# A change to a kernel

A Trainium2 kernel in Tile. Each change is traced through the code before it is run; then its result is given, and at the end why.

## The kernel

This version passes the check below. Parts that the changes do not touch are left out, as marked.

~~~python
from contextlib import ExitStack
import concourse.bass as bass
import concourse.tile as tile
from concourse import mybir
from concourse._compat import with_exitstack
from concourse.masks import make_identity
F32 = mybir.dt.float32
BF16 = mybir.dt.bfloat16
U16 = mybir.dt.uint16
FP8 = mybir.dt.float8e5
I32 = mybir.dt.int32
U32 = mybir.dt.uint32
AF = mybir.ActivationFunctionType
ALU = mybir.AluOpType
AX = mybir.AxisListType
PSUM = bass.MemoryType.PSUM
DRAM = bass.MemoryType.DRAM
P = 128
BANK = 512
# ... lines 20 to 25 left out
SLOTS = 24
CAPS = (21, 13, 12, 11, 11, 10, 10, 9, 9, 9, 8, 8, 8, 7, 7, 6, 6, 6, 5, 5, 4, 2)
TABLE = (("kk", 32), ("lane", 128), ("part", 1), ("lt", 128), ("ident", 128))
def table():
    import numpy as np
    p = np.arange(P)[:, None]
    cols = {
        "kk": np.broadcast_to(np.arange(32), (P, 32)),
        "lane": np.broadcast_to(np.arange(P), (P, P)),
        "part": p,
        "lt": p < np.arange(P),
        "ident": p == np.arange(P),
    }
    return np.concatenate([cols[n].astype(np.float32) for n, _ in TABLE], axis=1)
@with_exitstack
def sparse_path(
    ctx: ExitStack,
    tc: tile.TileContext,
    x: bass.AP,
    adj: bass.AP,
    adjT: bass.AP,
    w0: bass.AP,
    a0: bass.AP,
    w1T: bass.AP,
    b1: bass.AP,
    w2: bass.AP,
    a2: bass.AP,
    msgT: bass.AP,
    msg_b: bass.AP,
    updT: bass.AP,
    upd_b: bass.AP,
    ln_w: bass.AP,
    ln_b: bass.AP,
# ... lines 59 to 64 stand in the diff
):
    nc = tc.nc
    N, D = x.shape
    NB = -(-N // P)
    NF = N // P
    NP = NB * P
# ... lines 71 to 79 stand in the diff
        return slice(b * P, (b + 1) * P)
    const = ctx.enter_context(tc.tile_pool(name="s_const", bufs=1))
    small = ctx.enter_context(tc.tile_pool(name="s_small", bufs=3))
    dram = ctx.enter_context(tc.tile_pool(name="s_dram", bufs=1, space=DRAM))
    W_ = 2 * D + 2 * HEADS + 2
    XD = const.tile([P, NB, W_], F32, name="XD")
    X = XD[:, :, :D]
    XP = XD[:, :, D : W_ - 2]
    H = XP[:, :, :D]
    DD = XD[:, :, W_ - 2 :]
    nc.gpsimd.memset(X[:, NF:, :], 0.0)
    for k in (slice(0, NF // 2), slice(NF // 2, NF)):
# ... lines 92 to 94 left out
    nc.sync.dma_start(X[: rows(NF), NF, :], x[NF * P :, :])
    TAB = const.tile([P, sum(w for _, w in TABLE)], F32, name="TAB")
    nc.scalar.dma_start(TAB, consts)
    part, at = {}, 0
    for name, w in TABLE:
        part[name] = TAB[:, at : at + w]
        at += w
    ident = part["ident"]
    def load_row(q, t, src):
        q.dma_start(t, src.partition_broadcast(P))
# ... lines 105 to 119 left out
    for h in range(HEADS):
        k = slice(h * HD, (h + 1) * HD)
# ... lines 122 to 132 left out
    for i, src in enumerate((msg_b, msg_b, upd_b)):
        nc.gpsimd.dma_start(BIAS[:1, i * D : (i + 1) * D], src.partition_broadcast(1))
# ... lines 135 to 139 left out
    nc.gpsimd.tensor_copy(LT, part["lt"])
    ONES = const.tile([P, P], F32, name="ONES")
    nc.vector.memset(ONES, 1.0)
    LANE = const.tile([P, P], BF16, name="LANE")
    nc.gpsimd.tensor_copy(LANE, part["lane"])
    SUM = const.tile([P, NB], F32, name="SUM")
    HALF = const.tile([P, NB], F32, name="HALF")
    nc.gpsimd.memset(HALF, -0.5)
    FL = const.tile([P, 8], F32, name="FL")
    nc.gpsimd.memset(FL, 0.0)
    V = const.tile([P, NB, SLOTS], F32, name="V")
    nc.gpsimd.memset(V, 0.0)
    LIDX = const.tile([P, NB, SLOTS], U32, name="LIDX")
    PERM = const.tile([P, NB], U32, name="PERM")
    PERMF = const.tile([P, NB], F32, name="PERMF")
    RANK = const.tile([P, NB], U32, name="RANK")
    V_, S_, T_, G_ = nc.vector, nc.scalar, nc.tensor, nc.gpsimd
    newest = {}
    def pinned(i):
        e = i.ins.engine
        if e in newest:
            tc.add_manual_dep(
                i.ins, newest[e].name,
                mybir.DependencyInfo(mybir.DependencyClass.NoSync, mybir.DependencyReason.DATA),
                reason="order",
            )
        newest[e] = i.ins
        return i
    def rsqrt(dst, v, shape, tag, keep=lambda i: i):
        y = small.tile(shape, F32, name=f"rs_y{tag}")
        t = small.tile(shape, F32, name=f"rs_t{tag}")
# ... lines 171 to 173 left out
        for step in range(3):
            keep(nc.vector.scalar_tensor_tensor(t, y, -0.5, y, ALU.mult, ALU.mult))
            keep(nc.vector.tensor_tensor(t, t, v, ALU.mult))
            to = dst if step == 2 else y
            keep(nc.vector.scalar_tensor_tensor(to, t, 1.5, y, ALU.add, ALU.mult))
    def norm_sums(bs):
        n = len(bs)
        mean = small.tile([P, n], F32, name=f"ln_a{n}")
        low = small.tile([P, n], F32, name=f"ln_b{n}")
        var = small.tile([P, n], F32, name=f"ln_v{n}")
        rstd = small.tile([P, n], F32, name=f"ln_r{n}")
        away = small.tile([P, n], F32, name=f"ln_m{n}")
        pinned(G_.tensor_scalar(mean, SUM[:, bs[0] : bs[-1] + 1], -1.0 / D, None, ALU.mult))
        pinned(G_.tensor_scalar(low, mean, float(D) ** -0.5, None, ALU.mult))
        def squares():
            for i, b in enumerate(bs):
                junk = small.tile([P, D], F32, name="squares")
                pinned(S_.activation(
                    junk, X[:, b, :], AF.Square, bias=low[:, i : i + 1], scale=float(D) ** -0.5,
                    accum_out=var[:, i : i + 1],
                ))
            pinned(G_.tensor_scalar(var, var, LN_EPS, None, ALU.add))
            pinned(G_.tensor_tensor(rstd, var, HALF[:, :n], ALU.pow))
            pinned(G_.tensor_tensor(away, mean, rstd, ALU.mult))
        def norm():
            for i, b in enumerate(bs):
                pinned(S_.activation(
                    X[:, b, :], X[:, b, :], AF.Identity, bias=away[:, i : i + 1],
                    scale=rstd[:, i : i + 1],
                ))
        return squares, norm
    def groups(n):
        return [range(b, min(b + n, NB)) for b in range(0, NB, n)]
    def transposed(blocks, ps, name="tr_ps"):
        t = ps.tile([P, BANK], F32, name=name)
        for i, b in enumerate(blocks):
            nc.tensor.transpose(t[:, blk(i)], b, ident)
# ... lines 211 to 230 stand in the diff
        nc.vector.tensor_tensor(rest, src, dst[:, :, 0], ALU.subtract)
# ... lines 232 to 238 stand in the diff
        tc.tile_pool(name="s1_ps", bufs=2, space=PSUM) as ps,
        tc.tile_pool(name="s1_w", bufs=1, space=PSUM) as pw,
    ):
        TOP = one.tile([P, NB, NP], FP8, name="TOP")
        nc.vector.memset(TOP.bitcast(F32)[:, :, N // 4 :], 0.0)
        nc.vector.memset(TOP.bitcast(F32)[:, NF, : N // 4], 0.0)
        for bs in groups(4):
            for k in (bs[: NF - bs[0]], bs[NF - bs[0] :]):
                if len(k):
                    r = rows(k[0])
                    nc.sync.dma_start(
# ... lines 250 to 258 stand in the diff
            n = len(bs)
            g = slice(bs[0], bs[-1] + 1)
            xt = transposed([X[:, b, :] for b in bs], ps)
            t = ps.tile([P, 4, D], F32, name="hw_ps")
            for i, b in enumerate(bs):
                nc.tensor.matmul(t[:, i, :], xt[:, blk(i)], W0, start=True, stop=True)
            nc.scalar.copy(H[:, g, :], t[:, :n, :])
            for i, b in enumerate(bs):
                junk = sb.tile([P, D], F32, name="junk")
                nc.vector.scalar_tensor_tensor(
                    junk, t[:, i, :], 1.0, A1, ALU.mult, ALU.mult, accum_out=U[:, b : b + 1]
                )
            parts(UW[:, g, :], U[:, g], sb, n)
        def patterns(bs):
            for jb in bs:
                m = TOP[:, jb, :].bitcast(U16)[:, : N // 2]
                nc.vector.tensor_scalar(m, m, 0x2020, None, ALU.bitwise_and)
                for ib in range(NB):
                    nc.tensor.matmul(
                        ws[:, ib, :], TOP[:, jb, blk(ib)], UW[:, jb, :],
                        start=jb == 0 and ib == 0, stop=jb == NB - 1,
# ... lines 280 to 282 left out
        features(todo[0])
        for i, bs in enumerate(todo):
            if i + 1 < len(todo):
                features(todo[i + 1])
            patterns(bs)
        t = ps.tile([P, BANK], F32, name="tr_ps")
        nc.tensor.transpose(t[:, :P], W2[:, :D], ident)
        w2t = sb.tile([P, D], F32, name="w2t")
        nc.scalar.copy(w2t, t[:, :P])
        t = ps.tile([P, 4, D], F32, name="hw_ps")
        nc.tensor.matmul(t[:, 0, : 2 * HEADS], w2t, AJI, start=True, stop=True)
        nc.scalar.copy(W2[:, D:], t[:, 0, : 2 * HEADS])
# ... lines 295 to 297 left out
        nc.vector.tensor_reduce(e, ACC[:, :, 0:3], AX.X, ALU.add)
        nc.vector.scalar_tensor_tensor(e, e, ALPHA, e, ALU.mult, ALU.max)
        ends = one.tile([P, 2], F32, name="ends")
        nc.vector.tensor_reduce(ends[:, 0:1], e, AX.X, ALU.max)
        nc.vector.tensor_reduce(ends[:, 1:2], e, AX.X, ALU.min)
        nc.vector.tensor_scalar(ends[:, 1:2], ends[:, 1:2], -1.0, None, ALU.mult)
        t = ps.tile([P, BANK], F32, name="tr_ps")
        nc.tensor.transpose(t[:2, :P], ends, ident)
        top = one.tile([2, 1], F32, name="top")
        nc.vector.tensor_reduce(top, t[:2, :P], AX.X, ALU.max)
        two = one.tile([2, 2], F32, name="two")
        nc.vector.tensor_scalar(two, ident[:2, :2], top, None, ALU.mult)
        t = ps.tile([P, 4, D], F32, name="hw_ps")[:, 0, :2]
        nc.tensor.matmul(t, ONES[:2, :], two, start=True, stop=True)
        neg = one.tile([P, 2], F32, name="neg")
        nc.vector.tensor_scalar(neg, t, -1.0, None, ALU.mult)
        nc.scalar.activation(f, e, AF.Exp, bias=neg[:, 0:1])
        parts(F4, f, one, NB)
        span = one.tile([P, 2], F32, name="span")
        nc.vector.tensor_tensor(span[:, 0:1], neg[:, 0:1], neg[:, 1:2], ALU.add)
        nc.vector.tensor_scalar(FL[:, 0:1], span[:, 0:1], -60.0, None, ALU.is_lt)
        nc.vector.tensor_tensor(span[:, 1:2], neg[:, 0:1], neg[:, 1:2], ALU.min)
# ... lines 320 to 326 stand in the diff
            t = room[i][:, at[i] : at[i] + words]
            at[i] += words
            return t if dtype == F32 else t.bitcast(dtype)[:, :n]
        def table_of(t, k):
            return t.rearrange("p (b k) -> p b k", k=k)
        def compare(t, shape, a, b):
            nc.vector.tensor_tensor(
                t, a.unsqueeze(2).to_broadcast(shape), b.unsqueeze(1).to_broadcast(shape),
                ALU.is_equal,
            )
        deg = space(0, NB, F32)
        nc.vector.tensor_scalar(deg, ACC[:, :, 3], K - 1.0, 0.0, ALU.min, ALU.max)
        shape = [P, NB, K]
        oh = table_of(space(0, NB * K, BF16), K)
        compare(oh, shape, deg, part["kk"])
        before = table_of(space(0, (NB + 1) * K, BF16), K)
# ... lines 343 to 345 left out
        longer = [space(0, 2 * K, F32) for _ in range(2)]
# ... lines 347 to 349 left out
        for i, s in enumerate((1, 2, 4, 8, 16)):
# ... lines 351 to 354 left out
        t = ps.tile([P, BANK], F32, name="q_ps")[:, :K]
        nc.tensor.matmul(t, ONES, longer[1][:, :K], start=True, stop=False)
        nc.tensor.matmul(t, LT, all_, start=False, stop=True)
        base = space(0, K, F32)
        nc.vector.tensor_copy(base, t)
        place = table_of(space(0, NB * K, F32), K)
        nc.vector.tensor_tensor(
            place, before[:, :NB, :], base.unsqueeze(1).to_broadcast(shape), ALU.add
# ... lines 363 to 365 left out
        nc.vector.tensor_reduce(rank, place, AX.X, ALU.add)
        ri = space(0, NB, F32).bitcast(I32)
        nc.vector.tensor_copy(ri, rank)
        nc.vector.tensor_copy(RANK, rank)
        hi = space(0, NB, F32).bitcast(I32)
        nc.vector.tensor_scalar(hi, ri, 7, None, ALU.logical_shift_right)
        nc.vector.tensor_scalar(ri, ri, P - 1, None, ALU.bitwise_and)
        hif = space(0, NB, F32)
        nc.vector.tensor_copy(hif, hi)
        lof = space(0, NB, F32)
        nc.vector.tensor_copy(lof, ri)
        A = table_of(space(1, NB * P, BF16), P)
        for b in range(NB):
            nc.vector.tensor_scalar(A[:, b, :], LANE, lof[:, b : b + 1], None, ALU.is_equal)
        shape = [P, NB, NB]
        on = table_of(space(1, NB * NB, BF16), NB)
        compare(on, shape, hif, part["kk"][:, :NB])
        B = space(1, 2 * NB * NB, BF16).rearrange("p (b a k) -> p b a k", a=2, k=NB)
        nc.vector.tensor_tensor(
            B[:, :, 0, :], on, part["kk"][:, :NB].unsqueeze(2).to_broadcast(shape), ALU.mult
        )
        nc.vector.tensor_scalar(B[:, :, 1, :], on, part["part"], None, ALU.mult)
        t = ps.tile([P, BANK], F32, name="q_ps")[:, : 2 * NB]
        for b in range(NB):
            nc.tensor.matmul(
                t, A[:, b, :], B[:, b, :, :].rearrange("p a b -> p (a b)"),
                start=b == 0, stop=b == NB - 1,
            )
# ... lines 394 to 420 stand in the diff
        def firsts(bs):
            g = slice(bs[0], bs[-1] + 1)
            j = small.tile([P, NB], F32, name="jf")[:, g]
            up = small.tile([P, NB], F32, name="up")[:, g]
# ... lines 425 to 435 stand in the diff
                pinned(nc.vector.max(V[:, b, 0:8], t))
                yield 1.0
            else:
                c = junk.tile([P, 16 * 8], F32, name="cand")[:, : 8 * pieces]
                for k in range(pieces):
                    at = slice((N - 1) * k // pieces, (N - 1) * (k + 1) // pieces)
                    pinned(nc.vector.max(c[:, 8 * k : 8 * k + 8], t[:, at]))
                for k in range(rounds):
                    o = V[:, b, 8 * k : 8 * k + 8]
                    pinned(nc.vector.max(o, c))
                    if k < rounds - 1:
                        pinned(nc.vector.match_replace(c, o, c, -1.0))
                yield 1.0 + 0.1 * rounds
# ... lines 449 to 465 stand in the diff
        tc.tile_pool(name="l_z", bufs=1, space=PSUM) as pz,
        tc.tile_pool(name="l_t", bufs=2, space=PSUM) as pt,
    ):
        short = junk.tile([P, BANK], F32, name="short")
        nc.gpsimd.memset(short, 0.0)
        signs = [junk.tile([P, 3 * BANK], BF16, name=f"sign{i}") for i in range(2)]
        passes = entries(nat, junk)
        due = [0.0]
        def search(n):
            due[0] += n
            while due[0] > 0.0:
                done = next(passes, None)
                if done is None:
                    break
                due[0] -= done
        def scaled(jb):
            pinned(S_.activation(H[:, jb, :], H[:, jb, :], AF.Copy, scale=f[:, jb : jb + 1]))
        def finish(layer, bs, sT):
            n = len(bs)
            g = slice(bs[0], bs[-1] + 1)
            o = pt.tile([P, BANK], F32, name="o_ps")
            for j in range(n):
                pinned(T_.transpose(o[:, blk(j)], sT[:, blk(j)], ident))
            yield
# ... lines 490 to 497 stand in the diff
                    X[:, b, :], y[:, j, :] if layer else o[:, blk(j)],
                    1.0 if layer else RZ[:, b : b + 1], X[:, b, :], ALU.mult, ALU.add,
                    accum_out=SUM[:, b : b + 1],
                ))
            squares, norm = norm_sums(bs)
            yield
            yield
            squares()
            yield
            yield
            norm()
            yield
            o = pt.tile([P, BANK], F32, name="o_ps")
            for j, b in enumerate(bs):
                pinned(T_.transpose(o[:, blk(j)], X[:, b, :], ident))
            yield
            xt = small.tile([P, BANK], F32, name="xt")
            pinned(S_.copy(xt[:, : n * P], o[:, : n * P]))
            yield
            if layer:
                K = D + 2 * HEADS
                ts = []
                for k in range(0, n, 2):
                    m = min(2, n - k)
                    t = pt.tile([P, BANK], F32, name="q_ps")[:, : 2 * K]
                    ts.append((k, m, t.rearrange("p (b k) -> p b k", k=K)))
                    for i in range(m):
                        pinned(T_.matmul(
                            ts[-1][2][:, i, :], xt[:, blk(k + i)], W2, start=True, stop=True
                        ))
                yield
                for k, m, t in ts:
                    b = bs[0] + k
# ... lines 531 to 537 stand in the diff
                for b in bs:
                    i = G_.indirect_dma_start(
                        TS, bass.IndirectOffsetOnAxis(ap=RANK[:, b : b + 1], axis=0),
                        XD[:, b, :], None,
                    )
                    tc.declare_no_dep(i.ins, group="TS", reason="each row has a place of its own")
                    tc.add_to_no_dep_group("TS", i.ins)
            else:
                t = pt.tile([P, BANK], F32, name="q_ps").rearrange("p (b k) -> p b k", k=D)
                for i in range(n):
# ... lines 548 to 596 stand in the diff
            def step():
                for s in list(drain):
# ... lines 599 to 667 stand in the diff
                sums = RZ[:, g]
                nb = len(blocks)
                pinned(V_.tensor_copy(CNT[:, g], z[:, :nb, 3]))
                pinned(V_.tensor_reduce(sums, z[:, :nb, 0:3], AX.X, ALU.add))
# ... lines 672 to 689 stand in the diff
    OWN = late.tile([P, NB, W_], F32, name="OWN")
    X3 = late.tile([P, NB, D], F32, name="X3")
    with (
        tc.tile_pool(name="l2", bufs=1) as one,
        tc.tile_pool(name="l2b", bufs=2) as sb,
        tc.tile_pool(name="l2_ps", bufs=2, space=PSUM) as ps,
    ):
        sets = (range(0, 6), range(6, 12), range(12, 18), range(18, NB))
        gas = {}
        for k, bs in enumerate(sets):
            ga = gas[k] = one.tile([P, len(bs), D + HEADS], F32, name=f"ga{k}")
            for i, b in enumerate(bs):
                pinned(G_.indirect_dma_start(
                    ga[:, i, :], None, TA, bass.IndirectOffsetOnAxis(ap=LIDX[:, b, 0:1], axis=0)
                ))
        for k, bs in enumerate(sets):
# ... lines 706 to 716 left out
        pinned(V_.tensor_tensor(
            up, j, PERMF.unsqueeze(2).to_broadcast([P, NB, SLOTS - 1]), ALU.is_ge
# ... lines 719 to 722 left out
        pinned(V_.tensor_scalar(C, ident, 1.0 / D, None, ALU.subtract))
        t = ps.tile([P, BANK], F32, name="tr_ps")
        pinned(T_.matmul(t[:, :D], C, WD, start=True, stop=True))
        pinned(S_.copy(WC, t[:, :D]))
        AM = one.tile([P, NB, 2], F32, name="AM")
        pinned(V_.tensor_scalar(AM[:, :, 1], V[:, :, 0], 1.0, MASK, ALU.subtract, ALU.mult))
        E = one.tile([P, NB, 2, HEADS], F32, name="E")
        mid = [None] * len(sets)
        def scaled_scores(k, i):
            g = slice(sets[k][0], sets[k][-1] + 1)
            e = E[:, g, i, :]
            pinned(V_.scalar_tensor_tensor(
                e, e, HSCALE, AM[:, g, i].unsqueeze(2).to_broadcast([P, len(sets[k]), HEADS]),
                ALU.mult, ALU.add,
            ))
        def own_scores(k):
            g = slice(sets[k][0], sets[k][-1] + 1)
# ... lines 740 to 745 left out
        def shares(k):
            n = len(sets[k])
            g = slice(sets[k][0], sets[k][-1] + 1)
# ... lines 749 to 753 left out
            pinned(V_.tensor_tensor(
                e, e, top.unsqueeze(2).to_broadcast([P, n, 2, HEADS]), ALU.subtract
            ))
            p = sb.tile([P, 6, 2, HEADS], F32, name="p", bufs=3)[:, :n]
            pinned(S_.activation(p, e, AF.Exp))
# ... lines 759 to 761 left out
        def rows2(k):
            bs = sets[k]
            n = len(bs)
            g = slice(bs[0], bs[-1] + 1)
# ... lines 766 to 771 left out
            pinned(V_.tensor_tensor(
                vh, vh, top.unsqueeze(3).to_broadcast([P, n, HEADS, HD]), ALU.mult
# ... lines 774 to 776 left out
            for lo in range(0, n, 4):
                some = bs[lo : lo + 4]
                t = ps.tile([P, BANK], F32, name="tr_ps")
                for i, b in enumerate(some):
                    pinned(T_.transpose(t[:, blk(i)], XO[:, b, :], ident))
                ts.append((lo, len(some), t))
            t = sb.tile([P, 4, 6], F32, name="sums", bufs=4)[:, :, :n]
            pinned(V_.tensor_reduce(t[:, 0], XO[:, g], AX.X, ALU.add))
# ... lines 785 to 787 left out
        def squares(k):
            bs = sets[k]
            ts, t = mid[k]
            for i, b in enumerate(bs):
                junk = small.tile([P, D], F32, name="squares")
                pinned(S_.activation(
                    junk, XO[:, b, :], AF.Square, bias=t[:, 1, i : i + 1], scale=float(D) ** -0.5,
# ... lines 795 to 797 left out
            for lo, m, tr in ts:
                xt = small.tile([P, BANK], F32, name="xt")
                pinned(S_.copy(xt[:, : m * P], tr[:, : m * P]))
                z = ps.tile([P, 4, D], F32, name="d_ps", bufs=4)
                for i in range(m):
                    pinned(T_.matmul(z[:, i, :], xt[:, blk(i)], WC, start=True, stop=True))
                zs.append((lo, m, z))
            mid[k] = zs, t
        def roots(k):
# ... lines 807 to 809 left out
            rsqrt(t[:, 3], t[:, 2], [P, n], f"2_{n}", pinned)
            pinned(V_.tensor_tensor(t[:, 0], t[:, 0], t[:, 3], ALU.mult))
        def rows3(k):
# ... lines 813 to 815 left out
            for lo, m, z in zs:
                for i in range(m):
                    pinned(S_.activation(
                        yd[:, lo + i, :], z[:, i, :], AF.Copy, scale=t[:, 3, lo + i : lo + i + 1]
                    ))
            for i, b in enumerate(bs):
                i = G_.indirect_dma_start(
                    TD, bass.IndirectOffsetOnAxis(ap=PERM[:, b : b + 1], axis=0), yd[:, i, :], None
# ... lines 824 to 826 left out
        def norm3(k):
            zs, t = mid[k]
            for i, b in enumerate(sets[k]):
                pinned(S_.activation(
                    X3[:, b, :], XO[:, b, :], AF.Identity, bias=t[:, 0, i : i + 1],
                    scale=t[:, 3, i : i + 1],
                ))
        last = len(sets) - 1
# ... lines 835 to 850 left out
    SETS = ((0, 4), (4, 8), (8, 12), (12, 16), (16, 19), (19, 22))
    with (
        tc.tile_pool(name="l3", bufs=1) as one,
        tc.tile_pool(name="l3_g", bufs=4) as gp,
        tc.tile_pool(name="l3_w", bufs=2) as wp,
        tc.tile_pool(name="l3_o", bufs=3) as op,
        tc.tile_pool(name="l3_s", bufs=3) as sb,
        tc.tile_pool(name="l3_ps", bufs=2, space=PSUM) as ps,
    ):
# ... lines 860 to 897 left out
        def product(t, parts):
            for n, (a, b) in enumerate(parts):
                pinned(T_.matmul(t, a, b, start=n == 0, stop=n == len(parts) - 1))
# ... lines 901 to 955 left out
        def norms(i):
            lo, hi = SETS[i]
# ... lines 958 to 983 left out
        def stores(k):
            while ready and ready[0][0] <= k:
                _, b, h = ready.pop(0)
# ... lines 987 to 1014 left out
def general_path(
# ... lines 1016 to 1033 left out
):
    nc = tc.nc
    N, D = x.shape
    NB = -(-N // P)
    NF = N // P
    NC = -(-N // BANK)
    HD = D // HEADS
    HSCALE = float(HD) ** -0.5
    def rows(b):
        return min(P, N - b * P)
    def cols(c):
        return slice(c * BANK, min(N, (c + 1) * BANK))
    const = ctx.enter_context(tc.tile_pool(name="const", bufs=1))
    small = ctx.enter_context(tc.tile_pool(name="small", bufs=4))
    dram = ctx.enter_context(tc.tile_pool(name="scratch", bufs=1, space=DRAM))
    ident = const.tile([P, P], F32, name="ident")
    make_identity(nc, ident)
    X = const.tile([P, NB, D], F32, name="X")
    XT = const.tile([P, N], F32, name="XT")
    H = const.tile([P, NB, D], F32, name="H")
# ... lines 1054 to 1117 left out
    def project(b, w, ps, name="pj_ps"):
# ... lines 1119 to 1147 left out
    with (
        tc.tile_pool(name="l0a", bufs=1) as sb,
        tc.tile_pool(name="l0a_ps", bufs=2, space=PSUM) as ps,
# ... lines 1151 to 1162 left out
    with (
        tc.tile_pool(name="l0b", bufs=3) as sb,
        tc.tile_pool(name="l0b_ps", bufs=1, space=PSUM) as ps,
    ):
        acc = ps.tile([2, NC * BANK], F32, name="e_ps")
# ... lines 1168 to 1187 left out
    with (
        tc.tile_pool(name="l0c_e", bufs=1) as eb,
        tc.tile_pool(name="l0c", bufs=2) as sb,
        tc.tile_pool(name="l0c_t", bufs=3, space=PSUM) as ps,
        tc.tile_pool(name="l0c_o", bufs=2, space=PSUM) as pso,
    ):
# ... lines 1194 to 1197 left out
        for b in range(NB):
# ... lines 1199 to 1217 left out
            pt = sb.tile([P, NB, P], F32, name="pt")
# ... lines 1219 to 1231 left out
    dinv = const.tile([P, NB], F32, name="dinv")
    with (
        tc.tile_pool(name="l1", bufs=3) as sb,
        tc.tile_pool(name="l1s", bufs=1) as one,
    ):
        d1 = one.tile([P, NB], F32, name="d1")
# ... lines 1238 to 1242 left out
        with tc.tile_pool(name="l1a_ps", bufs=2, space=PSUM) as ps:
# ... lines 1244 to 1252 left out
        with tc.tile_pool(name="l1b_ps", bufs=1, space=PSUM) as ps:
            acc = ps.tile([P, NC * BANK], F32, name="c_ps")
# ... lines 1255 to 1265 left out
        with tc.tile_pool(name="l1c_ps", bufs=4, space=PSUM) as ps:
# ... lines 1267 to 1278 left out
    with (
        tc.tile_pool(name="l2_one", bufs=1) as one,
        tc.tile_pool(name="l2", bufs=2) as sb,
    ):
        sj = one.tile([P, HEADS, N], F32, name="sj")
        si = one.tile([P, NB, HEADS], F32, name="si")
        with (
            tc.tile_pool(name="l2a", bufs=1) as pre,
            tc.tile_pool(name="l2a_ps", bufs=2, space=PSUM) as ps,
# ... lines 1288 to 1314 left out
        with (
            tc.tile_pool(name="l2_t", bufs=3, space=PSUM) as ps,
            tc.tile_pool(name="l2_o", bufs=2, space=PSUM) as pso,
        ):
            for b in range(NB):
                r = rows(b)
                a = sb.tile([P, N], F32, name="a")
                nc.sync.dma_start(a[:r], adj[b * P : b * P + r, :])
                nc.vector.tensor_scalar(a[:r], a[:r], 1.0, MASK, ALU.subtract, ALU.mult)
                for h in range(HEADS):
# ... lines 1325 to 1328 left out
                    top = small.tile([P, 1], F32, name="top")
# ... lines 1330 to 1334 left out
                    total = small.tile([P, 1], F32, name="total")
# ... lines 1336 to 1338 left out
                    pt = sb.tile([P, NB, P], F32, name="pt")
                    transpose_weights(pt, p, r, ps)
                    k2 = slice(h * HD, (h + 1) * HD)
                    o = pso.tile([P, HD], F32, name="o")
                    for k in range(NB):
                        nc.tensor.matmul(
                            o[:r], pt[: rows(k), k, :r], H[: rows(k), k, k2],
# ... lines 1346 to 1353 left out
    d_rows = dram.tile([D, N], F32, name="d_rows")
    with (
        tc.tile_pool(name="l3_one", bufs=1) as one,
    ):
        S = H
        agg = one.tile([P, NB, D], F32, name="agg")
        with (
            tc.tile_pool(name="l3a", bufs=1) as pre,
            tc.tile_pool(name="l3a_ps", bufs=2, space=PSUM) as ps,
        ):
# ... lines 1364 to 1367 left out
            for b in range(NB):
                r = rows(b)
                t = project(b, MA, ps)
                nc.vector.tensor_tensor(S[:r, b, :], t[:r], MSG_B[:r], ALU.add)
        per = -(-NB // 3)
        with (
            tc.tile_pool(name="l3_adj", bufs=1) as ab,
            tc.tile_pool(name="l3_d", bufs=2) as db,
            tc.tile_pool(name="l3_m", bufs=3) as mb,
        ):
            for b0 in range(0, NB, per):
                bs = range(b0, min(b0 + per, NB))
                res = {}
                for b in bs:
                    res[b] = ab.tile([P, N], F32, name=f"adj{b}", tag=f"adj{b - b0}")
                    nc.sync.dma_start(res[b][: rows(b)], adj[b * P : b * P + rows(b), :])
                for d in range(D):
                    row = db.tile([P, N], F32, name="row")
                    nc.sync.dma_start(row, d_rows[d, :].partition_broadcast(P))
                    for b in bs:
                        r = rows(b)
                        m = mb.tile([P, N], F32, name="m")
                        nc.scalar.activation(m[:r], row[:r], AF.Gelu, bias=S[:r, b, d : d + 1])
# ... lines 1391 to 1394 left out
        with (
            tc.tile_pool(name="l3b", bufs=1) as sb,
            tc.tile_pool(name="l3b_ps", bufs=2, space=PSUM) as ps,
        ):
            aggT = sb.tile([P, N], F32, name="aggT")
            transpose_blocks(aggT, agg, ps)
            for b in range(NB):
                r = rows(b)
# ... lines 1403 to 1405 left out
                y = small.tile([P, D], F32, name="y")
# ... lines 1407 to 1411 left out
            for b in range(NB):
                r = rows(b)
                y = small.tile([P, D], F32, name="y")
# ... lines 1415 to 1420 left out
    if NF < NB:
        nc.sync.dma_start(out[NF * P :, :], X[: rows(NF), NF, :])
def off_diagonal(a):
    n = len(a)
    return a.reshape(-1)[1:].reshape(n - 1, n + 1)[:, :-1].reshape(n, n - 1)
def kernel(**inputs):
    import numpy as np
    import concourse.bacc as bacc
    from concourse.bass_utils import run_bass_kernel_spmd
    g = {k: np.asarray(v) for k, v in inputs.items()}
    laid = {
        "x": g["x"],
        "adj": g["adj"],
        "adjT": g["adj"].T,
        "w0": g["L0_gnn_W"],
        "a0": g["L0_gnn_a"],
        "w1T": g["L1_gnn_W"].T,
        "b1": g["L1_gnn_b"],
        "w2": g["L2_gnn_W"],
        "a2": g["L2_gnn_a"].reshape(-1, 1),
        "msgT": g["L3_gnn_msg_w"].T,
        "msg_b": g["L3_gnn_msg_b"],
        "updT": g["L3_gnn_upd_w"].T,
# ... lines 1444 to 1452 stand in the diff
    arrays, args = {}, []
    for name, a in laid.items():
        a = np.ascontiguousarray(a)
        arrays[f"in_{name}"] = a
        args.append(
            nc.dram_tensor(f"in_{name}", a.shape, mybir.dt.from_np(a.dtype), kind="ExternalInput").ap()
        )
    out = nc.dram_tensor("out_x", g["x"].shape, F32, kind="ExternalOutput").ap()
    with tile.TileContext(nc) as tc:
        with tc.tile_pool(name="keep", bufs=1) as keep:
            flag = keep.tile([1, 1], I32, name="flag")
# ... lines 1464 to 1469 stand in the diff
~~~

## The check

Each version is built for the chip and then run in the instruction-level simulator with its race detector on. The run must end, and the outputs must be finite and agree with the reference within bounds. A version can fail by a data race, a semaphore race, a deadlock, NaN or inf, wrong values, a read of memory that it has not written, or a refusal by the build. The simulator fills memory that was never written with NaN and refuses most reads of bytes that still belong to an earlier tile. Tile gives a tile its slot at its first write; tiles of one tag take their slots in the order in which the code first writes them, while other ready work may be reordered; a deadlock over slots is found when the kernel is built.

## Change 1, to the kernel above

~~~diff
--- before.py
+++ after.py
@@ -59,6 +59,8 @@
     adjo: bass.AP,
     diag: bass.AP,
     high: bass.AP,
+    adjL: bass.AP,
+    adjR: bass.AP,
     consts: bass.AP,
     out: bass.AP,
     flag: bass.AP,
@@ -71,9 +73,9 @@
     NC = -(-N // BANK)
     HD = D // HEADS
     HSCALE = float(HD) ** -0.5
-    RESIDENT = 4
     HALVES = (range(0, 3), range(3, NC))
-    FIRST = HALVES[0][-1] * BANK + BANK
+    SIDES = (adjL, adjR)
+    BUFFERS = 10
     def rows(b):
         return min(P, N - b * P)
     def blk(b):
@@ -211,20 +213,18 @@
         xt = small.tile([P, BANK], F32, name="xt")
         nc.scalar.copy(xt[:, : len(blocks) * P], t[:, : len(blocks) * P])
         return xt
+    stage = ExitStack()
+    lists = stage.enter_context(tc.tile_pool(name="s_lists", bufs=1))
+    BACK = lists.tile([P, NB, P], BF16, name="BACK")
+    BLOCK = lists.tile([P, NB, NB], BF16, name="BLOCK")
     HAVE = const.tile([P, NB], F32, name="HAVE")
     CNT = const.tile([P, NB], F32, name="CNT")
-    stage = ExitStack()
-    lists = stage.enter_context(tc.tile_pool(name="s_lists", bufs=1))
-    held = stage.enter_context(tc.tile_pool(name="s_held", bufs=1))
-    S = lists.tile([P, NP], F32, name="S")
-    nc.gpsimd.memset(S[:, N:], 0.0)
     ACC = lists.tile([P, NB, 4], F32, name="ACC")
     UW = lists.tile([P, NB, 4], BF16, name="UW")
     nc.vector.memset(UW[:, :, 3:4], 1.0)
     F4 = lists.tile([P, NB, 4], BF16, name="F4")
     nc.vector.memset(F4[:, :, 3:4], 1.0)
     f = lists.tile([P, NB], F32, name="f")
-    resident = {}
     def parts(dst, src, pool, n):
         rest = pool.tile([P, n], F32, name=f"rest{n}")
         nc.vector.tensor_copy(dst[:, :, 0], src)
@@ -232,7 +232,7 @@
         nc.vector.tensor_copy(dst[:, :, 1], rest)
         nc.vector.tensor_tensor(rest, rest, dst[:, :, 1], ALU.subtract)
         nc.vector.tensor_copy(dst[:, :, 2], rest)
-    incoming = stage.enter_context(tc.tile_pool(name="l_at", bufs=4))
+    incoming = stage.enter_context(tc.tile_pool(name="l_at", bufs=BUFFERS))
     with (
         tc.tile_pool(name="s1", bufs=1) as one,
         tc.tile_pool(name="s1b", bufs=2) as sb,
@@ -250,9 +250,6 @@
                         TOP[:r, k[0] : k[-1] + 1, :N],
                         high[k[0] * P : k[-1] * P + r, :].rearrange("(b p) n -> p b n", p=r),
                     )
-        for jb in range(RESIDENT):
-            a = resident[jb] = held.tile([P, N], F32, name=f"held{jb}")
-            nc.sync.dma_start(a[:, :FIRST], adjT[jb * P : (jb + 1) * P, :FIRST])
         U = one.tile([P, NB], F32, name="U")
         ws = pw.tile([P, NB, 4], F32, name="w_ps")
         def features(bs):
@@ -320,7 +317,7 @@
         nc.vector.tensor_scalar(FL[:, 1:2], span[:, 1:2], -1e6, None, ALU.is_lt)
     def order(ps, nat):
         K = 32
-        room = [nat.tile([P, N - 1], F32, name="nat") for _ in range(2)]
+        room = [nat.tile([P, N], F32, name="nat") for _ in range(2)]
         at = [0, 0]
         def space(i, n, dtype):
             words = n if dtype != BF16 else -(-n // 2)
@@ -394,27 +391,43 @@
         nc.vector.tensor_scalar(PERMF, t[:, :NB], float(P), None, ALU.mult)
         nc.vector.tensor_tensor(PERMF, PERMF, t[:, NB:], ALU.add)
         nc.vector.tensor_copy(PERM, PERMF)
+        nc.vector.tensor_copy(ri, PERMF)
+        nc.vector.tensor_scalar(hi, ri, 7, None, ALU.logical_shift_right)
+        nc.vector.tensor_scalar(ri, ri, P - 1, None, ALU.bitwise_and)
+        nc.vector.tensor_copy(hif, hi)
+        nc.vector.tensor_copy(lof, ri)
+        for b in range(NB):
+            nc.vector.tensor_scalar(BACK[:, b, :], LANE, lof[:, b : b + 1], None, ALU.is_equal)
+        compare(BLOCK, shape, hif, part["kk"][:, :NB])
         self1 = space(0, NB, F32)
         nc.vector.tensor_scalar(self1, DG, 0.0, None, ALU.is_gt)
         nc.vector.tensor_tensor(DD[:, :, 1], ACC[:, :, 3], self1, ALU.subtract)
         nc.vector.tensor_copy(DD[:, :, 0], DG)
-    def degrees(ps, dinv, bs):
-        n = len(bs)
-        t = ps.tile([P, BANK], F32, name="q_ps")[:, : 2 * n].rearrange("p (b k) -> p b k", k=2)
-        for i, b in enumerate(bs):
-            pinned(T_.matmul(t[:, i, :], S[:, blk(b)], ONES[:, :2], start=True, stop=True))
-        def rest():
-            d1 = small.tile([P, n], F32, name=f"d1{n}")
-            pinned(V_.tensor_scalar(d1, t[:, :, 0], 1.0, 1e-30, ALU.add, ALU.max))
-            pinned(G_.tensor_tensor(dinv[:, bs[0] : bs[-1] + 1], d1, HALF[:, :n], ALU.pow))
-        return rest
+    def in_order_of_rows(ps, dst, src):
+        s3 = small.tile([P, NB, 3], BF16, name="back3")
+        parts(s3, src, small, NB)
+        B = lists.tile([P, NB, 3, NB], BF16, name="back_b")
+        for i in range(3):
+            pinned(V_.tensor_tensor(
+                B[:, :, i, :], BLOCK, s3[:, :, i].unsqueeze(2).to_broadcast([P, NB, NB]), ALU.mult
+            ))
+        t = ps.tile([P, BANK], F32, name="q_ps")[:, : 3 * NB]
+        for b in range(NB):
+            pinned(T_.matmul(
+                t, BACK[:, b, :], B[:, b, :, :].rearrange("p a b -> p (a b)"),
+                start=b == 0, stop=b == NB - 1,
+            ))
+        pinned(V_.tensor_reduce(dst, t.rearrange("p (a b) -> p b a", b=NB), AX.X, ALU.add))
+    NAT = 4
+    summed = [0]
+    SD = lists.tile([P, NB], F32, name="SD")
     IX = const.tile([P, NB, SLOTS], U32, name="IX")
     nc.gpsimd.memset(IX, 0)
     def entries(nat, junk):
         tiles = {}
         def load(b):
             if b < NB:
-                t = tiles[b] = nat.tile([P, N - 1], F32, name="nat")
+                t = tiles[b] = nat.tile([P, N], F32, name="nat")
                 pinned(nc.gpsimd.indirect_dma_start(
                     t, None, adjo, bass.IndirectOffsetOnAxis(ap=PERM[:, b : b + 1], axis=0)
                 ))
@@ -425,11 +438,12 @@
             pinned(V_.tensor_copy(j, IX[:, g, 0]))
             pinned(V_.tensor_tensor(up, j, PERMF[:, g], ALU.is_ge))
             pinned(V_.tensor_tensor(LIDX[:, g, 0], j, up, ALU.add))
-        for b in range(3):
+        for b in range(NAT):
             load(b)
         yield 0.0
         for b in range(NB):
-            t = tiles.pop(b)
+            whole = tiles.pop(b)
+            t = whole[:, : N - 1]
             rounds = -(-CAPS[b] // 8)
             pieces = (1, 8, 16)[rounds - 1]
             if pieces == 1:
@@ -449,17 +463,25 @@
             for k in range(rounds):
                 s = slice(8 * k, 8 * k + 8)
                 pinned(nc.vector.max_index(IX[:, b, s], V[:, b, s], t))
+                if not k:
+                    d = SD[:, b : b + 1]
+                    pinned(V_.tensor_reduce(d, V[:, b, : 8 * rounds], AX.X, ALU.add))
+                    pinned(V_.tensor_tensor(d, d, whole[:, N - 1 :], ALU.add))
+                    summed[0] = b + 1
                 if k == rounds - 1:
-                    load(b + 3)
+                    load(b + NAT)
                     if b == 15 or b == NB - 1:
                         firsts(range(0 if b == 15 else 16, b + 1))
                 yield 1.0
     dinv = lists.tile([P, NB], F32, name="dinv")
+    DS = lists.tile([P, NB], F32, name="DS")
+    TH = dram.tile([NP, D], F32, name="TH")
+    HS = lists.tile([P, NB, D], F32, name="HS")
     TA = dram.tile([NP, D + HEADS], F32, name="TA")
     TS = dram.tile([NP, W_], F32, name="TS")
     H2 = lists.tile([P, NB, D], F32, name="H2")
     with (
-        tc.tile_pool(name="l_nat", bufs=3) as nat,
+        tc.tile_pool(name="l_nat", bufs=NAT) as nat,
         tc.tile_pool(name="l_junk", bufs=1) as junk,
         tc.tile_pool(name="l_s", bufs=2) as sb,
         tc.tile_pool(name="l_acc", bufs=3, space=PSUM) as pa,
@@ -490,8 +512,13 @@
             if layer:
                 y = sb.tile([P, 4, D], F32, name="y1")
                 for j, b in enumerate(bs):
+                    pinned(V_.scalar_tensor_tensor(
+                        y[:, j, :], H2[:, b, :], dinv[:, b : b + 1], o[:, blk(j)],
+                        ALU.mult, ALU.add,
+                    ))
+                for j, b in enumerate(bs):
                     pinned(S_.activation(
-                        y[:, j, :], o[:, blk(j)], AF.Relu, scale=dinv[:, b : b + 1]
+                        y[:, j, :], y[:, j, :], AF.Relu, scale=dinv[:, b : b + 1]
                     ))
             for j, b in enumerate(bs):
                 pinned(V_.scalar_tensor_tensor(
@@ -531,7 +558,7 @@
                     pinned(S_.copy(XP[:, b : b + m, :], t[:, :m, :]))
                 yield
                 yield
-                nc.sync.dma_start(
+                nc.scalar.dma_start(
                     TA[bs[0] * P : (bs[-1] + 1) * P, :].rearrange("(b p) c -> p b c", p=P),
                     XP[:, g, : D + HEADS],
                 )
@@ -548,49 +575,53 @@
                     pinned(T_.matmul(t[:, i, :], ONES, B1, start=True, stop=False))
                     pinned(T_.matmul(t[:, i, :], xt[:, blk(i)], W1, start=False, stop=True))
                 yield
-                for i, b in enumerate(bs):
-                    pinned(S_.activation(
-                        H2[:, b, :], t[:, i, :], AF.Copy, scale=dinv[:, b : b + 1]
+                pinned(S_.copy(H2[:, g, :], t[:, :n, :]))
+                nc.scalar.dma_start(
+                    TH[bs[0] * P : (bs[-1] + 1) * P, :].rearrange("(b p) d -> p b d", p=P),
+                    H2[:, g, :],
+                )
+            yield
+        passes4 = [(layer, h) for layer in range(2) for h in range(2)]
+        loaded, done = [], [0]
+        def load_ahead(limit=4 * NB):
+            while len(loaded) < min(limit, 4 * NB, done[0] + BUFFERS):
+                (layer, h), jb = passes4[len(loaded) // NB], len(loaded) % NB
+                w = SIDES[h].shape[1]
+                a = incoming.tile([P, 3 * BANK], F32, name="ah")[:, :w]
+                loaded.append(a)
+                if layer:
+                    pinned(G_.indirect_dma_start(
+                        a, None, SIDES[h], bass.IndirectOffsetOnAxis(ap=PERM[:, jb : jb + 1], axis=0)
                     ))
-            yield
+                else:
+                    nc.sync.dma_start(a, SIDES[h][blk(jb), :])
         def half_of(layer, h, weights, each, end, later):
             half = HALVES[h]
             lo, hi = half[0] * BANK, min(N, (half[-1] + 1) * BANK)
             acc = [pa.tile([P, BANK], F32, name="acc") for _ in half]
-            streamed = [jb for jb in range(NB) if jb not in resident]
-            turn = streamed + sorted(resident) if h else sorted(resident) + streamed
-            def product(n, jb, a, i):
-                k = slice((half[i] * BANK) - lo, min(N, (half[i] + 1) * BANK) - lo)
-                w = k.stop - k.start
-                own = layer == 1 and jb in range(half[i] * 4, half[i] * 4 + 4)
+            base = (2 * layer + h) * NB
+            def product(n, a, i):
+                w = min(BANK, hi - lo - i * BANK)
                 pinned(T_.matmul(
-                    acc[i][:, :w], weights[: rows(jb), jb, :], a[: rows(jb), k],
-                    start=n == 0, stop=n == NB - 1 and not own,
+                    acc[i][:, :w], weights[:, n, :], a[:, i * BANK : i * BANK + w],
+                    start=n == 0, stop=n == NB - 1,
                 ))
-                if own:
-                    k = blk(jb - half[i] * 4)
-                    pinned(T_.matmul(
-                        acc[i][:, k.start : min(k.stop, w)], weights[: rows(jb), jb, :],
-                        ident[: rows(jb), : rows(jb)], start=False, stop=n == NB - 1,
-                    ))
             steps = [(2 + 5 * i, finish(*args)) for i, args in enumerate(later)]
             last = []
-            for n, jb in enumerate(turn):
+            for n in range(NB):
                 now = [s for k, s in steps if k <= n]
                 for s in now:
                     next(s, None)
-                r = rows(jb)
-                if jb in resident:
-                    a = resident[jb][:, lo:hi]
+                a = loaded[base + n]
+                if n < NB - (5 if h else 1):
+                    for i in range(len(half)):
+                        product(n, a, i)
                 else:
-                    a = incoming.tile([P, 3 * BANK], F32, name="ah")[:, : hi - lo]
-                    nc.sync.dma_start(a[:r], adjT[jb * P : jb * P + r, lo:hi])
-                if n < NB - (RESIDENT if h else 1):
-                    for i in range(len(half)):
-                        product(n, jb, a, i)
-                else:
-                    last.append((n, jb, a))
-                each(n, jb, a, lo, hi)
+                    last.append((n, a))
+                each(n, a, lo, hi)
+                if not last:
+                    done[0] = base + n + 1
+                    load_ahead(base + n + 9)
                 for s in now:
                     next(s, None)
             ends, drain = [], []
@@ -599,69 +630,55 @@
                     if next(s, 0) == 0 or next(s, 0) == 0:
                         drain.remove(s)
             for i, c in enumerate(half):
-                for n, jb, a in last:
-                    product(n, jb, a, i)
+                for n, a in last:
+                    product(n, a, i)
                 w = min(N, (c + 1) * BANK) - c * BANK
                 sT = short if w < BANK else sb.tile([P, BANK], F32, name="sT", bufs=3)
                 pinned(S_.copy(sT[:, :w], acc[i][:, :w]))
                 ends.append((layer, range(c * 4, min(NB, c * 4 + 4)), sT))
-                if h and layer:
+                if i == 0:
+                    end()
+                if h:
                     step()
                     drain.append(finish(*ends[-1]))
-            end()
+            done[0] = base + NB
+            load_ahead(base + NB + 8)
             while drain:
                 step()
-            return ends
+                if not layer:
+                    search(0.5)
+            return [] if h else ends
         RZ = lists.tile([P, NB], F32, name="RZ")
         later = []
         for jb in range(2):
             scaled(jb)
+        load_ahead()
         for h, half in enumerate(HALVES):
             blocks = range(half[0] * 4, min(NB, half[-1] * 4 + 4))
             z = pz.tile([P, 12, 4], F32, name="z")
-            behind, more = [], []
+            behind = []
             def pattern(z=z, blocks=blocks, behind=behind):
-                n, jb, m = behind.pop()
-                r = rows(jb)
+                n, m = behind.pop()
                 for i in range(len(blocks)):
                     pinned(T_.matmul(
-                        z[:, i, :], m[:r, blk(i)], F4[:r, jb, :],
+                        z[:, i, :], m[:, blk(i)], F4[:, n, :],
                         start=n == 0 and i == 0, stop=n == NB - 1, skip_group_check=True,
                     ))
-            def each0(n, jb, a, lo, hi, h=h, behind=behind, pattern=pattern, more=more):
-                r = rows(jb)
-                if h == 0 and jb + 2 < NB:
-                    scaled(jb + 2)
+            def each0(n, a, lo, hi, h=h, behind=behind, pattern=pattern):
+                if h == 0 and n + 2 < NB:
+                    scaled(n + 2)
                 m = signs[n % 2]
                 if h and n < 2:
                     nc.gpsimd.memset(m[:, hi - lo :], 0.0)
-                pinned(S_.activation(m[:r, : hi - lo], a[:r], AF.Sign))
+                pinned(S_.activation(m[:, : hi - lo], a, AF.Sign))
                 if behind:
                     pattern()
-                behind.append((n, jb, m))
+                behind.append((n, m))
                 if h == 0 and n == 0:
                     order(pt, nat)
                     next(passes)
-                if jb not in resident:
-                    first = jb == RESIDENT
-                    s = resident[0][:r, lo:hi] if first else S[:r, lo:hi]
-                    pinned(V_.tensor_tensor(S[:r, lo:hi], s, a[:r], ALU.add))
-                if h == 0 and n in (9, 11, 13, 15):
-                    b = (n - 9) // 2
-                    nc.sync.dma_start(
-                        resident[b][:, FIRST:], adjT[b * P : (b + 1) * P, FIRST:]
-                    )
-                b = {9: 1, 13: 2, 17: 3}.get(n, 0) if h == 0 else jb if jb in resident else 0
-                if b:
-                    pinned(V_.tensor_tensor(
-                        S[:, lo:hi], S[:, lo:hi], resident[b][:, lo:hi], ALU.add
-                    ))
-                if h == 1 and n == 3:
-                    more.append(degrees(pt, dinv, range(0, HALVES[1][0] * 4)))
-                if h == 1 and n == 4:
-                    more.pop()()
-                if h or n >= 12:
-                    search(0.62)
+                if h or n >= 9:
+                    search(0.85 if h else 1.0)
             def end0(z=z, blocks=blocks, pattern=pattern):
                 pattern()
                 g = slice(blocks[0], blocks[-1] + 1)
@@ -672,18 +689,43 @@
                 pinned(V_.tensor_scalar(sums, sums, 1e-30, None, ALU.max))
                 pinned(V_.reciprocal(sums, sums))
             later = half_of(0, h, H, each0, end0, later)
+        def given(bs):
+            while summed[0] <= bs[-1]:
+                search(0.5)
+            g = slice(bs[0], bs[-1] + 1)
+            pinned(V_.tensor_scalar(SD[:, g], SD[:, g], 1.0, 1e-30, ALU.add, ALU.max))
+            pinned(G_.tensor_tensor(DS[:, g], SD[:, g], HALF[:, : len(bs)], ALU.pow))
+        def features(k):
+            pinned(G_.indirect_dma_start(
+                HS[:, k, :], None, TH, bass.IndirectOffsetOnAxis(ap=PERM[:, k : k + 1], axis=0)
+            ))
+        def weights(k):
+            pinned(S_.activation(HS[:, k, :], HS[:, k, :], AF.Copy, scale=DS[:, k : k + 1]))
+        EARLY = 10
+        given(range(EARLY))
+        for k in range(4):
+            features(k)
+        weights(0)
         for h, half in enumerate(HALVES):
-            more = []
-            def each1(n, jb, a, lo, hi, h=h, more=more):
-                if h == 0 and n == 2:
-                    more.append(degrees(pt, dinv, range(HALVES[1][0] * 4, NB)))
-                if h == 0 and n == 3:
-                    more.pop()()
-                search(0.87)
+            def each1(n, a, lo, hi, h=h):
+                if h:
+                    return
+                if n + 4 < NB:
+                    features(n + 4)
+                search(0.95)
+                k = n + 2
+                if EARLY <= k < NB and k % 2 == 0:
+                    given(range(k, k + 2))
+                if n + 1 < NB:
+                    weights(n + 1)
             def end1():
+                if later_half:
+                    return
                 for _ in passes:
                     pass
-            later = half_of(1, h, H2, each1, end1 if h else lambda: None, later)
+                in_order_of_rows(pt, dinv, DS)
+            later_half = h
+            later = half_of(1, h, HS, each1, end1, later)
     stage.close()
     TD = dram.tile([NP, D], F32, name="TD")
     late = ctx.enter_context(tc.tile_pool(name="late", bufs=1))
@@ -1444,9 +1486,14 @@
         "upd_b": g["L3_gnn_upd_b"],
         "ln_w": g["L3_gnn_ln_w"],
         "ln_b": g["L3_gnn_ln_b"],
-        "adjo": np.pad(off_diagonal(g["adj"]), ((0, -len(g["adj"]) % P), (0, 0))),
+        "adjo": np.pad(
+            np.concatenate([off_diagonal(g["adj"]), g["adj"].diagonal()[:, None]], 1),
+            ((0, -len(g["adj"]) % P), (0, 0)),
+        ),
         "diag": np.pad(g["adj"].diagonal(), (0, -len(g["adj"]) % P)).reshape(-1, P).T,
         "high": g["adj"].T.astype(mybir.dt.np(FP8)),
+        "adjL": np.pad(g["adj"].T[:, : 3 * BANK], ((0, -len(g["adj"]) % P), (0, 0))),
+        "adjR": np.pad(g["adj"].T[:, 3 * BANK :], ((0, -len(g["adj"]) % P), (0, 0))),
         "table": table(),
     }
     nc = bacc.Bacc("TRN2", target_bir_lowering=False, num_devices=1)
@@ -1464,6 +1511,6 @@
             sparse_path(tc, *args, out, flag)
             dense = nc.values_load(flag, min_val=0, max_val=1)
             with tc.If(dense > 0):
-                general_path(tc, *args[:-4], out)
+                general_path(tc, *args[:-6], out)
     r = run_bass_kernel_spmd(nc, [arrays], core_ids=[0])
     return r.results[0]["out_x"]
~~~

### Trace

1. Hunks in order.
 - Signature gains `adjL`, `adjR`; `RESIDENT`/`FIRST` go; `SIDES` and `BUFFERS = 10` come.
 - Pool `s_lists` loses `S` and gains `BACK`, `BLOCK`; pool `s_held` goes; `l_at` goes from 4 to 10 slots.
 - Held loads leave the first stage.
 - `order`: the rooms are N wide, and `BACK`/`BLOCK` are built from `PERMF`.
 - `degrees` goes; `in_order_of_rows`, `NAT = 4`, `SD` come; `nat` tiles are N wide.
 - `entries` sums `V` and the diagonal into `SD`.
 - New `DS`, DRAM `TH`, `HS`.
 - `finish`: the self term moves to a Vector instruction; the `TA` store moves to the scalar queue; H2 is copied unscaled and stored to `TH`.
 - `load_ahead`, a new `half_of`, new `each0`, `given`, `features`, `weights`, `each1`, `end1`.
 - Host: wider `adjo`, padded `adjL`/`adjR`, `args[:-6]`.

2. Arguments. After `ln_b` the host order is adjo, diag, high, adjL, adjR, table, the same as in the signature. Six trailing entries go to the sparse path only, so `args[:-6]` is right. `off_diagonal` is (N, N-1) and the diagonal is (N, 1), so rows are N wide, like the tile `[P, N]`.

3. Sizes. `SETS` ends at 22, so NB = 22 and NC = 6 by `HALVES` and the `short` handling; N is between 2689 and 2815. The real N is not printed; take 2708, with rows(21) = 20. The left side is 1536 wide and the right 1172; both fit `3 * BANK`. Both sides have 2816 rows, so any `PERM` value up to 2815 is in bounds.

4. Rooms in `order`. Room 1 holds A (22*128 BF16 = 1408 words), `on` (242) and B (484): 2134 of 2708. `ri`, `hi`, `hif`, `lof` are reused, not reallocated. Does the reuse harm A, B or RANK? A and B were computed from the old values, and Tile orders the overwrite behind those reads; RANK comes from `rank`, which is not reused. Closed.

5. Does `in_order_of_rows` invert the permutation? `BACK[p,b,m]` is 1 where the low 7 bits of PERM at position (b,p) equal m; `BLOCK[p,b,a]` is 1 where the high part equals a. The matmul over p and b gives, at (m, a), the DS value of the position whose row is a*128+m. That is the wanted order. The three BF16 pieces carry DS nearly to fp32; output is 66 columns in one bank, one start at b = 0 and one stop at b = 21. `"p (a b) -> p b a"` with b = 22 gives a = 3, reduced on X. Only VectorE reads the PSUM tile, once per instruction. Closed.

6. Slots of `nat`. Two rooms, then loads 0..3: loads 0 and 1 take the free slots, while 2 and 3 wait for the rooms. The rooms' readers are all emitted in `order`, before `next(passes)`. Load 4 follows the last `max_index` of tile 0, and the read `whole[:, N - 1 :]` happens at k = 0, at or before that. Load b+4 therefore never waits on a later instruction.

7. Is SD the degree? `V[:, b, : 8 * rounds]` is written before the index rounds. With one round the top 8 come from t; with 2 or 3 they come from 64 or 128 candidates, and the `-1.0` replacements cannot be selected while zeros or positives remain. Off-diagonal zeros add 0. The diagonal is in column N-1. Rows so far beyond the caps that they have more than `8 * rounds` entries would be wrong, but this selection already provides V; whether left-out lines flag them is not visible. Padding rows give SD = 0 and DS = 1, finite.

8. Slots of `ah`. Before layer 0, indices 0..9 are loaded with done = 0. After n = 0, done = 1 and the limit is 9: nothing. After n = 1 the limit is 10: nothing. After n = 2, done = 3 and the limit 11 loads index 10, whose slot was index 0, all reads emitted. In a right half with base 22, `last` starts at n = 17; after n = 16 the limit is 47, so indices to 46 exist, with index 43 the last needed. Unreleased are 39..46: eight of ten. After the products, done = 44 and the limit is 52, so layer 1 starts with eight tiles. In left halves, after n = 20 the limit is base+29, leaving 21..28 live. Every `loaded[base + n]` exists, and every slot wait points backwards.

9. Can pinned gathers on GpSimd close a cycle? The first layer 1 gather (index 44) is emitted at n = 14 of the right half. It waits for the readers of index 34 (n = 12), which were emitted earlier on TensorE and ScalarE. PERM has been ready since `order`. No later GpSimd instruction is needed by those readers.

10. Padding rows. Products now use all 128 partitions of block 21. In layer 0 H and F4 there come from zero X and from ACC = 0 (TOP padding is memset), finite; the padded matrix rows are 0 and Sign gives 0. `m[:, hi - lo :]` is memset in the right half for both buffers. No NaN enters through 0 times unwritten bytes.

11. Drain of `finish`, now also in layer 0. Each step advances a generator twice. Counting yields gives pairs: transposes and add; empty and squares; empty and norm; transposes and `xt` copy; matmul and H2 copy. Is a PSUM tile held across another generator's pair? No: `o_ps` and `q_ps` are written and read within a pair. In layer 1, two `q_ps` tiles are written and read in one pair too. In the loop, starts at n = 2, 7, 12 give ten advances each before the next begins, covering the layer 0 segments, and there is room by n = 21. `end()` runs at i = 0, before the first drained finish reads RZ.

12. TH and HS. All of the left half's finishes complete in the right loop and the right's in `while drain`, so the code writes all 22 TH blocks before `features(0)`. Is a DRAM write behind a gather? Both go through a Tile DRAM tile, tracked by Tile; the Trainium skill's DMA page requires the completion semaphore for such a read after write, and Tile emits it. The H2 copies precede the store and H2 is not rewritten.

13. `each1`. HS blocks 0..3 come first, then n+4 until n = 17 gives 21. DS: 0..9 early, then k = 10 at n = 8 up to k = 20 at n = 18. `weights(n + 1)` at n = 9 reads DS[10], written at n = 8; the last is 21 at n = 20. `given` loops until `summed` passes its block; each pass adds 0.5, and `summed` reaches 22, so it ends.

14. `end1`. With `later_half` = 0 it exhausts the searches and computes dinv at the left half's end. The first layer 1 `finish` runs in the right half, after that, so `H2 * dinv + o` reads written bytes. The result is relu(dinv*(dinv*H2 + sum adj*DS*H2)), the former formula with the self term. No generator is live when `q_ps` is taken there, since layer 0's right half returns [].

15. Space. Removed: four `held` tiles of 4N = 10832 bytes (43328) and S (11264). Added in layer stages: l_at 36864, nat about 10.8 KB, HS 11264, BACK 5632, BLOCK 968, back_b 2904, about 1 KB small. Net growth is near 15 KB. In the first stage, beside TOP (61952 bytes), it is only about 3 KB. The absolute total cannot be formed, since many constant tiles are left out; the printed large ones (XD, lists, 61440 of l_at, 43 KB of nat, junk) stay below the 208 KiB the skill's SBUF page gives. PSUM: 3 acc, 1 z, 4 in `l_t` = 8 banks, as before.

16. Weighing. No race, cycle or wrong index was found. The riskiest new access is the gather of HS from TH with scaling by DS; it is closed by the full drain before `features(0)` and by `given(range(k, k + 2))` running ahead of `weights(n + 1)`. The remaining risk is the space total, which cannot be fully formed. The forecast is a pass.

Verdict before the run: it passes the check (chance of passing: 82 in 100).

### Result

The version passed the check.

## Why change 1 passed

A near version read memory that it had not written, or went out of bounds:

~~~text
RuntimeError: Attempt to read data for sbuf tensor SD_872 (id: 85) accessed memory that's partially uninitialized
~~~

From that version to this one:

~~~diff
--- before.py
+++ after.py
@@ -420,4 +420,5 @@
         pinned(V_.tensor_reduce(dst, t.rearrange("p (a b) -> p b a", b=NB), AX.X, ALU.add))
     NAT = 4
+    summed = [0]
     SD = lists.tile([P, NB], F32, name="SD")
     IX = const.tile([P, NB, SLOTS], U32, name="IX")
@@ -467,4 +468,5 @@
                     pinned(V_.tensor_reduce(d, V[:, b, : 8 * rounds], AX.X, ALU.add))
                     pinned(V_.tensor_tensor(d, d, whole[:, N - 1 :], ALU.add))
+                    summed[0] = b + 1
                 if k == rounds - 1:
                     load(b + NAT)
@@ -689,4 +691,6 @@
             later = half_of(0, h, H, each0, end0, later)
         def given(bs):
+            while summed[0] <= bs[-1]:
+                search(0.5)
             g = slice(bs[0], bs[-1] + 1)
             pinned(V_.tensor_scalar(SD[:, g], SD[:, g], 1.0, 1e-30, ALU.add, ALU.max))
~~~

The place most likely to break was `given`, which reads and rewrites `SD[:, g]` and derives `DS` from it. The columns come from the generator `entries`, which `search` advances by an estimated cost. Nothing in that pacing promises that block b is summed before `given` asks for it. Tile can order a read only behind writes already emitted by the code, so a missing write produces no wait.

`while summed[0] <= bs[-1]:` with `search(0.5)` keeps emitting passes until `summed[0] = b + 1`, set right after both `SD` instructions, covers the last requested block. It ends: 0.5 is added each time, the generator runs on through block 21, and the largest request, `range(20, 22)`, needs `summed[0]` = 22.

The near version lacked exactly the counter, its update and this loop. Its message names `SD` as "partially uninitialized", which fits a slice with some columns summed and later ones not. Which `given` call failed is not named. By the printed costs it was not `given(range(EARLY))`: layer 0 spends at least 13 * 1.0 + 22 * 0.85 = 31.7, and block 9 is summed once 31.1 is spent. A later pair is likely, by the same count `range(18, 20)`. The rule is from the message and the check: a read of unwritten bytes like this VectorE read of `SD` is refused. The write-before-read order is set by the code.

On a chip. No chip run of this version is shown, and a pass in the simulator leaves that open.

The trace in hindsight. Step 13 decided it: "`given` loops until `summed` passes its block" describes the loop the near version lacked. The step also gives its termination and the schedule of pairs from n = 8 to n = 18, which the near version shared. Step 3 assumed N = 2708; step 7 left open whether hidden lines flag rows beyond the caps; step 15 could not form the SBUF total because constant tiles are left out. The pass settles the space doubt for the build, and shows values within bounds on the test's inputs; it does not settle rows beyond the caps.

To carry over. When a consumer reads columns produced by a generator paced by estimated costs, check for a counter or loop that forces the last needed column's write to be emitted before the read, and check that the loop ends.
